# A change to a kernel

A Trainium2 kernel in Tile. Each change is traced through the code before it is run; then its result is given, and at the end why.

## The inputs

From the reference program:

~~~python
kernel_name = 'mk_prb_d4_jaxref_r8_2ae51d'
~~~

The reference program's inputs, by name, type and shape:

~~~text
L0_attn_x: float32 [16, 256, 128]
L0_attn_log_A: float32 [128, 64]
L0_attn_B_param: float32 [128, 64]
L0_attn_C_param: float32 [128, 64]
L0_attn_D_param: float32 [128]
L0_attn_log_dt: float32 [128]
L0_attn_ln_gamma: float32 [128]
L0_attn_ln_beta: float32 [128]
L0_attn_W_out: float32 [128, 128]
L0_attn_b_out: float32 [128]
L0_ffn_ln_scale: float32 [128]
L0_ffn_ln_bias: float32 [128]
L0_ffn_gate_w: float32 [8, 128]
L0_ffn_Wg: float32 [8, 128, 256]
L0_ffn_Wu: float32 [8, 128, 256]
L0_ffn_Wd: float32 [8, 256, 128]
L0_ffn_sWg: float32 [128, 256]
L0_ffn_sWu: float32 [128, 256]
L0_ffn_sWd: float32 [256, 128]
L1_attn_Wq: float32 [128, 128]
L1_attn_Wk: float32 [128, 128]
L1_attn_Wv: float32 [128, 128]
L1_attn_Wo: float32 [128, 128]
L1_attn_bo: float32 [128]
L1_ffn_w_gate: int32 [384, 128]
L1_ffn_w_up: int32 [384, 128]
L1_ffn_w_down: int32 [128, 384]
L2_attn_Wq: float32 [128, 128]
L2_attn_bq: float32 [128]
L2_attn_Wk: float32 [128, 128]
L2_attn_bk: float32 [128]
L2_attn_Wv: float32 [128, 128]
L2_attn_bv: float32 [128]
L2_attn_Wo: float32 [128, 128]
L2_attn_bo: float32 [128]
L2_ffn_w1_w: float32 [512, 128]
L2_ffn_w1_s: float32 [512]
L2_ffn_w2_w: float32 [512, 128]
L2_ffn_w2_s: float32 [512]
L2_ffn_h1_w: float32 [512, 512]
L2_ffn_h1_s: float32 [512]
L2_ffn_h2_w: float32 [512, 512]
L2_ffn_h2_s: float32 [512]
L2_ffn_w3_w: float32 [128, 512]
L2_ffn_w3_s: float32 [128]
L3_attn_Wq: float32 [128, 128]
L3_attn_Wk: float32 [128, 128]
L3_attn_Wv: float32 [128, 128]
L3_attn_Wo: float32 [128, 128]
L3_ffn_cn_w1: float32 [128, 128]
L3_ffn_cn_b1: float32 [128]
L3_ffn_cn_w2: float32 [128, 64]
L3_ffn_cn_b2: float32 [64]
L3_ffn_cn_w3: float32 [64, 32]
L3_ffn_cn_b3: float32 [32]
L3_ffn_cn_w4: float32 [32, 1]
L3_ffn_cn_b4: float32 [1]
L3_ffn_gc_w1: float32 [128, 64]
L3_ffn_gc_b1: float32 [64]
L3_ffn_gc_w2: float32 [64, 32]
L3_ffn_gc_b2: float32 [32]
L3_ffn_gc_w3: float32 [32, 1]
L3_ffn_gc_b3: float32 [1]
L3_ffn_adaptive_range: float32 [1]
~~~

## The kernel

This version passes the check below. Parts that the changes do not touch are left out, as marked.

~~~python
from contextlib import ExitStack, contextmanager
import numpy as np
import concourse.bass as bass
import concourse.tile as tile
from concourse import mybir
from concourse._compat import with_exitstack
F32 = mybir.dt.float32
BF16 = mybir.dt.bfloat16
I32 = mybir.dt.int32
AF = mybir.ActivationFunctionType
ALU = mybir.AluOpType
AX = mybir.AxisListType
PSUM = bass.MemoryType.PSUM
DRAM = bass.MemoryType.DRAM
P = 128
B, S, D = 16, 256, 128
NBLK = 8
NT = 4
E = 8
EPS = 1e-5
ISQ = float(1.0 / np.sqrt(8.0))
NEG = -1e30
HALVES = (range(0, 4), range(4, 8))
SLOTS = 256
TILES = B * S // SLOTS + E - 1
CONST = dict(ident=128, bones=128, twist=128, hmask=2, hone=2, pick=128, after=64, before=64)
CONST0 = dict(fine=16, coarse=16, rank=8, upper=128, fills=8, lower=64, tileno=TILES, rowno=1)
PK0 = dict(log_a=64, bpar=64, cpar=64, log_dt=64, dpar=32, lns=1, lnb=1, gate=8, gamma=1, beta=1, wout=128, bout=128)
PK1 = dict(wq=256, wk=256, wv=128, wo=128)
# ... lines 30 to 36 stand in the diff
    for name, n in spec.items():
        out[name] = slice(at, at + n)
        at += n
    return out, at
@with_exitstack
def program(ctx: ExitStack, tc: tile.TileContext, x, consts, consts0, rows, pk0, w0s, w0e, pk1, pk1i, pk2, pk3, out):
    nc = tc.nc
    cp = ctx.enter_context(tc.tile_pool(name="keep", bufs=1))
    dp = ctx.enter_context(tc.tile_pool(name="dram", bufs=1, space=DRAM))
    psum = {}
    def bank(name):
        return psum["now"].tile([P, 512], F32, tag="ps", name=name)
# ... lines 49 to 51 left out
    def banks(singles, pairs):
        with ExitStack() as st:
            tag = f"{len(psum)}_{singles}"
            psum["now"] = st.enter_context(
                tc.tile_pool(name=f"ps{tag}", bufs=singles, space=PSUM, reuse_waits="tile")
            )
            if pairs:
                psum["pairs"] = st.enter_context(
                    tc.tile_pool(name=f"pp{tag}", bufs=pairs, space=PSUM, reuse_waits="tile")
                )
            psum[tag] = True
            yield
    order = mybir.DependencyInfo(mybir.DependencyClass.NoSync, mybir.DependencyReason.DATA)
    def load(pool, src, spec, name, dt=F32, eng=None, behind=None):
# ... lines 66 to 68 left out
        if behind:
            tc.add_manual_dep(d.ins, behind.ins.name, order, reason="not ahead of it")
        return {k: t[:, s] for k, s in cols.items()}
    X = [cp.tile([P, NT, D], F32, tag=f"x{i}", name=f"x{i}") for i in range(NBLK)]
    xv = x.rearrange("(i n p) d -> i p n d", p=P, n=NT)
    ov = out.rearrange("(i n p) d -> i p n d", p=P, n=NT)
    xin = [nc.sync.dma_start(out=X[0], in_=xv[0])]
    early = ctx.enter_context(ExitStack())
    wp = early.enter_context(tc.tile_pool(name="l0w", bufs=1))
    W0 = load(wp, pk0, PK0, "pk0", eng=nc.scalar)
    W0.update(load(wp, consts0, CONST0, "consts0", eng=nc.scalar))
    C = load(cp, consts, CONST, "consts", eng=nc.scalar)
    for i in range(1, NBLK):
        xin.append(nc.sync.dma_start(out=X[i], in_=xv[i]))
    row = cp.tile([P, 2, D], F32, tag="row", name="row")
    ident = C["ident"]
# ... lines 85 to 87 left out
    xT = [cp.tile([P, 512], F32, tag=f"xT{i}", name=f"xT{i}") for i in range(NBLK)]
    def mm(o, l, r, start=True, stop=True):
        nc.tensor.matmul(o, l, r, start=start, stop=stop)
    def inv_std(pool, mv, n, name):
        v = pool.tile([P, n], F32, tag="rvar", name=f"v_{name}")
        r = pool.tile([P, n], F32, tag="rstd", name=name)
        nc.gpsimd.tensor_tensor(v, mv[:, :, 1], power[:, 0:n], ALU.add)
        nc.gpsimd.tensor_tensor(r, v, power[:, 16 : 16 + n], ALU.pow)
        return r
# ... lines 97 to 101 left out
        for _ in range(3):
# ... lines 103 to 106 left out
    def stats(pool, src, mv, name):
        st = pool.tile([P, NT, 6], F32, tag="bst", name=name)
        for t in range(NT):
            nc.vector.bn_stats(st[:, t, :], src[:, t, :])
            nc.vector.bn_aggr(mv[:, t, :], st[:, t, :])
    def normalise(dst, src, mv, r, at):
        for t in range(NT):
            nc.vector.tensor_scalar(
                dst[:, t, :], src[:, t, :], mv[:, at + t, 0:1], r[:, at + t : at + t + 1],
                ALU.subtract, ALU.mult,
            )
    def transpose4(src, name):
        ps = bank(name)
        for t in range(NT):
            nc.tensor.transpose(ps[:, t * P : (t + 1) * P], src[:, t, :], ident)
        return ps
    negm = []
    for n in range(2):
        t = cp.tile([P, 4, 2, 4, 2, 16], F32, tag=f"negm{n}", name=f"negm{n}")
        nc.gpsimd.memset(t, 0.0)
        negm.append(t)
    vals = []
    for n in range(2):
        t = cp.tile([P, 8, 8, 2, 16], F32, tag=f"vals{n}", name=f"vals{n}")
        nc.gpsimd.memset(t, 0.0)
        for j in range(2):
            nc.gpsimd.memset(t[64 * j : 64 * j + 64, :, :, j, 8:9], 1.0)
        vals.append(t)
    pick, after, before = (cp.tile([P, n], BF16, tag=k, name=k) for k, n in (("pick", 128), ("after", 64), ("before", 64)))
    def norm_steps(pool, blocks, layer, into=None):
        n = len(blocks) * NT
# ... lines 138 to 145 stand in the diff
            yield
            ps = transpose4(t, f"xnT{layer}_{i}")
            nc.scalar.copy(xT[i], ps)
            yield
    with early, banks(8, 0), tc.tile_pool(name="l0", bufs=2) as sp:
        shared = wp.tile([P, 6, 128], F32, tag="shared", name="shared")
        nc.sync.dma_start(out=shared.rearrange("p a b -> p (a b)"), in_=w0s)
        nc.sync.dma_start(out=row, in_=rows)
        W1 = load(cp, pk1, PK1, "pk1", eng=nc.sync)
        ones2 = wp.tile([P, P], F32, tag="ones2", name="ones2")
        nc.vector.memset(ones2, 1.0)
        sync = mybir.DependencyInfo(mybir.DependencyClass.Sync, mybir.DependencyReason.DATA)
        Z = wp.tile([P, 3, B, D], F32, tag="Z", name="Z")
# ... lines 159 to 161 left out
        for hf in range(2):
            XS.append(dp.tile([TILES * SLOTS, D], F32, tag=f"XS{hf}", name=f"XS{hf}"))
            YS.append(dp.tile([TILES * SLOTS, D], F32, tag=f"YS{hf}", name=f"YS{hf}"))
            flat = XS[hf].rearrange("(p n) d -> p n d", p=P)
            n = TILES * SLOTS // P
            fills.append([(flat[:, k : min(k + B, n), :], zero[:, 0 : min(B, n - k), :]) for k in range(0, n, B)])
        HN = NBLK // 2 * NT
        N = NBLK * NT
        scatters = [[], []]
        xn = [wp.tile([P, NT, D], F32, tag=f"xn{i}", name=f"xn{i}") for i in range(NBLK)]
        small = lambda name, hf, *shape: sp.tile([P, *shape], F32, tag=name, name=f"{name}_{hf}")
        V = nc.vector
        mvs, lgs = {}, {}
        def clear(hf):
            for o, i in fills[hf]:
                zeroed[hf].append(nc.sync.dma_start(out=o, in_=i))
        def spread(hf, ns):
            if hf not in mvs:
                mvs[hf] = small("mv0", hf, HN, 2)
            for n in ns:
                stats(sp, X[HALVES[hf][n]], mvs[hf][:, n * NT : (n + 1) * NT, :], f"st0_{hf}{n}")
        def scales(hf):
            mv = mvs[hf]
            v = small("rv0", hf, 2, HN)
            V.tensor_scalar(v[:, 0], mv[:, :, 1], EPS, None, ALU.add)
# ... lines 187 to 197 left out
        def plain(hf, n, by_act):
            i = HALVES[hf][n]
            mv, r, _, off, _, _ = mvs[hf]
# ... lines 201 to 234 left out
        slots = cp.tile([P, 2, 2, HN], I32, tag="slots", name="slots")
        top = [cp.tile([P, N], F32, tag=f"m{k}", name=f"m{k}") for k in range(2)]
        rows_of = wp.tile([P, 2, TILES], I32, tag="rows", name="rows")
        def route(hf):
# ... lines 239 to 241 left out
            wide = lambda a: a.unsqueeze(2).to_broadcast([P, HN, E])
# ... lines 243 to 295 left out
            base = full("base")
# ... lines 297 to 318 left out
        def scatter(hf, n, k):
# ... lines 320 to 325 left out
            for z in zeroed[hf]:
                tc.add_manual_dep(d.ins, z.ins.name, sync, reason="zeros before slots")
# ... lines 328 to 427 left out
        def again(i):
            return wp.tile([P, NT, D], F32, tag=f"xn{i}", name=f"xn1_{i}")
        def shared_expert(i):
# ... lines 431 to 441 left out
            xf = X[i].rearrange("p t d -> p (t d)")
            nc.vector.tensor_tensor(xf, xf, py, ALU.add)
        jobs = [(hf, j) for hf in range(2) for j in range(TILES)]
        live, experts = {}, {}
# ... lines 446 to 468 left out
        def turn_slots(k):
# ... lines 470 to 473 left out
            v["xT"] = sp.tile([P, SLOTS], F32, tag="xsT", name=f"xsT{k}", bufs=3)
# ... lines 475 to 509 left out
        def mixed(i):
            po = bank(f"po0_{i}")
            for t in range(NT):
                mm(po[:, t * P : (t + 1) * P], yT[:, t % 2, 2 * i + t // 2, :], mix, t == 0, t == NT - 1)
            xf = X[i].rearrange("p t d -> p (t d)")
# ... lines 515 to 522 left out
        with tc.manual_schedule(engines=ordered):
# ... lines 524 to 569 left out
        with tc.manual_schedule(engines=ordered):
# ... lines 571 to 589 left out
        with tc.manual_schedule(engines=ordered):
# ... lines 591 to 605 left out
        with tc.manual_schedule(engines=ordered | {mybir.EngineType.Pool}):
# ... lines 607 to 613 left out
            for k in range(NJ):
# ... lines 615 to 629 left out
                if 0 <= n < 12:
                    combine(0, n)
                    if n == 7:
                        norms.append(norm_steps(sp, (0, 1), 1, again))
                    if n == 11:
                        norms.append(norm_steps(sp, (2,), 1, again))
                if norms and next(norms[0], True):
                    norms.pop(0)
            for f in norms:
                for _ in f:
                    pass
        for k, t in (("pick", pick), ("after", after), ("before", before)):
            nc.vector.tensor_copy(t, C[k])
        left = [(0, n) for n in range(12, HN)] + [(1, n) for n in range(HN)]
        for hn in left[:6]:
            fetch_outputs(*hn)
        def rest():
            waiting = left[6:]
            for k in range(0, len(left), 2):
                for hn in left[k : k + 2]:
                    combine(*hn)
                    if waiting:
                        fetch_outputs(*waiting.pop(0))
                yield
                done = left[k + 1]
                if done[1] % NT == NT - 1:
                    yield from norm_steps(fp, (HALVES[done[0]][done[1] // NT],), 1)
    lp = ctx.enter_context(tc.tile_pool(name="late", bufs=1))
    W3 = load(lp, pk3, PK3, "pk3", eng=nc.sync, behind=stored)
    fp = ctx.enter_context(tc.tile_pool(name="work", bufs=2))
    until2 = ctx.enter_context(ExitStack())
    W2 = load(until2.enter_context(tc.tile_pool(name="late2", bufs=1)), pk2, PK2, "pk2", eng=nc.sync, behind=stored)
    def norm_half(blocks, layer, keep=None):
        mv = fp.tile([P, 4 * NT, 2], F32, tag="mv", name=f"mv{layer}_{blocks[0]}")
        for n, i in enumerate(blocks):
            stats(fp, X[i], mv[:, n * NT : (n + 1) * NT, :], f"st{layer}_{i}")
        r = inv_std(fp, mv, 4 * NT, f"r{layer}_{blocks[0]}")
        made = {}
        for n, i in enumerate(blocks):
            t = (keep or fp).tile([P, NT, D], F32, tag=f"xn{i}" if keep else "xn", name=f"xn{layer}_{i}")
            made[i] = t
            normalise(t, X[i], mv, r, n * NT)
# ... lines 672 to 678 stand in the diff
        def project(i):
            name = f"{layer}_{i}"
            t = blk[i] = dict(cx=ap_.tile([P, NT, D], F32, tag="cx", name=f"cx_{name}", bufs=3))
            for k in ("Qp", "Kp"):
                t[k] = ap_.tile([P, 2, 512], F32, tag=k, name=f"{k}_{name}")
            for k in ("Qm", "Km"):
                t[k] = ap_.tile([P, 2, 8, 2, 64], F32, tag=k, name=f"{k}_{name}")
            for T in range(2):
                ps = bank(f"pq{T}_{name}")
                mm(ps, w["wq"][:, T * P : (T + 1) * P], xT[i])
                nc.scalar.copy(t["Qp"][:, T, :], ps)
                for j in range(2):
                    nc.scalar.activation(t["Qm"][:, T, :, j, :], chunks(ps), AF.Copy, scale=C["hmask"][:, j : j + 1])
                yield
            for T in range(2):
                ps = bank(f"pk{T}_{name}")
                mm(ps, w["wk"][:, T * P : (T + 1) * P], xT[i])
                nc.scalar.copy(t["Kp"][:, T, :], ps)
                for j in range(2):
                    nc.vector.tensor_scalar(
                        t["Km"][:, T, :, j, :], chunks(t["Kp"][:, T, :]), C["hmask"][:, j : j + 1],
                        C["hone"][:, j : j + 1], ALU.mult, ALU.add,
                    )
                yield
            ps = bank(f"pv_{name}")
            for c in range(8):
                for j in range(2):
                    mm(
                        ps[64 * j : 64 * j + 64, c * 64 : (c + 1) * 64],
                        xT[i][:, c * 64 : (c + 1) * 64], w["wv"][:, 64 * j : 64 * j + 64],
                    )
            for j in range(2):
                r = slice(64 * j, 64 * j + 64)
                nc.scalar.copy(vals[i % 2][r, :, :, j, 0:8], ps[r].rearrange("p (c h k) -> p c h k", c=8, h=8))
            yield
        def score(tiles, lhs, rhs, parts, wide, cut, mask):
            for T in range(2):
                for c, at, k0, k1 in parts:
                    for g in range(4):
                        r = slice(32 * g, 32 * g + 32)
                        o = T * wide + at
# ... lines 720 to 733 left out
        def maxima(i, bl, step):
# ... lines 735 to 744 left out
            wide = 128 if step == 2 else 256
# ... lines 746 to 778 left out
        def weights(i, bl, step):
# ... lines 780 to 786 left out
            wide = 128 if step == 2 else 256
            E = t["E", bl, step] = ap_.tile([P, 4, 2 * wide], F32, tag=f"E{step}", name=f"E{step}_{name}", bufs=1)
# ... lines 789 to 792 left out
            for n in range(2):
                nc.scalar.activation(E[:, 2 * n : 2 * n + 2, :], se[n][:, :, 0 : 2 * wide], AF.Exp, scale=ISQ)
                if late:
                    for _, at in parts:
                        d = E.rearrange("p g (t q) -> p g t q", t=2)[:, 2 * n : 2 * n + 2, :, at : at + 64]
                        for j in range(2):
                            r = slice(64 * j, 64 * j + 64)
                            nc.gpsimd.affine_select(
                                out=d[r], in_=d[r], pattern=[[0, 2], [0, 2], [1, 64]], compare_op=ALU.is_ge, fill=0.0,
                                base=0, channel_multiplier=-1,
                            )
        def context(i, bl):
            t, name = blk[i], f"{layer}_{i}_{bl}"
            ps = bank(f"av_{name}")
            for n, (c, step, at, wide) in enumerate(((0, 0, 0, 256), (1, 1, 64, 256), (3, 1, 0, 256), (2, 2, 0, 128))):
                nq = 256 - 64 * c
                for T in range(2):
                    for g in range(4):
                        mm(
                            ps[32 * g : 32 * g + 32, (T + 1) * S - nq : (T + 1) * S],
                            vals[i % 2][:, 4 * bl + c, 4 * T + g].rearrange("p j k -> p (j k)"),
                            t["E", bl, step][:, g, T * wide + at : T * wide + at + nq], n == 0 and T == 0, n == 3 and T == 1,
                        )
            cu = t["cu", bl] = ap_.tile([P, 2, S], F32, tag="cu", name=f"cu_{name}")
            nc.scalar.copy(cu, ps.rearrange("p (t q) -> p t q", t=2))
        def divide(i, bl):
            t, name = blk[i], f"{layer}_{i}_{bl}"
            ps = bank(f"cu_{name}")
            for c in range(2):
                for T in range(2):
                    nc.tensor.transpose(
                        ps[:, (2 * c + T) * P : (2 * c + T + 1) * P], t["cu", bl][:, T, c * P : (c + 1) * P], ident
                    )
            p3 = ps.rearrange("p (h k) -> p h k", k=16)
            rd = ap_.tile([P, 32, 1], F32, tag="rd", name=f"rd_{name}")
            nc.vector.reciprocal(rd, p3[:, :, 8:9])
            nc.vector.tensor_tensor(
                t["cx"][:, 2 * bl : 2 * bl + 2, :].rearrange("p c (h k) -> p (c h) k", k=8), p3[:, :, 0:8],
                rd.to_broadcast([P, 32, 8]), ALU.mult,
            )
        def turn(i):
            name = f"{layer}_{i}"
            ps = transpose4(blk[i]["cx"], f"cxT_{name}")
            cT[i] = kp_.tile([P, 512], F32, tag="cT", name=f"cT_{name}", bufs=keep)
            nc.scalar.copy(cT[i], ps)
        seqs = [(i, bl) for i in blocks for bl in range(2)]
# ... lines 839 to 844 stand in the diff
                now, last, old = (seqs[k] if 0 <= k < len(seqs) else None for k in (s, s - 1, s - 2))
                if now and now[1] == 0 and now[0] != blocks[-1]:
                    coming = project(blocks[blocks.index(now[0]) + 1])
                for step in range(3):
                    if now:
# ... lines 850 to 855 stand in the diff
                        if turns:
                            turn(turns.pop())
                    elif step > 0:
                        next(coming, None)
                    if dense:
                        dense(s, 2 * step, cT)
                    if last:
                        weights(*last, step)
                    if old and step == (1 if late else 0):
                        divide(*old)
                        if old[1] == 1:
                            turns.append(old[0])
                    if step == 0:
                        next(coming, None)
                    if dense:
                        dense(s, 2 * step + 1, cT)
                if now:
                    shift(*now)
                if s < 3:
                    next(beside, None)
                if dense:
                    dense(s, 6, cT)
            for i in turns:
                turn(i)
            if dense:
                dense(len(seqs) + 2, 6, cT)
        return cT
    with tc.tile_pool(name="l1w", bufs=1) as wp:
        I1 = load(wp, pk1i, PK1I, "pk1i", dt=I32)
# ... lines 885 to 890 left out
        def gate(i, c):
            ps = bank(f"g1_{i}_{c}")
            mm(ps, F1["gate"][:, c * P : (c + 1) * P], xT[i])
            t = hs[i, c] = wp.tile([P, 512], F32, tag="h", name=f"h1_{i}_{c}", bufs=4)
            nc.scalar.activation(t, ps, AF.Tanh, scale=0.5)
            hs[i, c] = (t, ps)
        def up(i, c):
            t, g = hs[i, c]
            nc.vector.scalar_tensor_tensor(t, t, 1.0, g, ALU.add, ALU.mult)
            ps = bank(f"u1_{i}_{c}")
            mm(ps, F1["up"][:, c * P : (c + 1) * P], xT[i])
            nc.vector.tensor_tensor(t, t, ps, ALU.mult)
            hs[i, c] = t
        def down(i, cT):
            po = bank(f"po1_{i}")
            for t in range(NT):
                ot, ts_ = po[:, t * P : (t + 1) * P], slice(t * P, (t + 1) * P)
                for c in range(3):
                    mm(ot, hs[i, c][:, ts_], F1["down"][:, c * P : (c + 1) * P], c == 0, False)
                mm(ot, cT[i][:, ts_], W1["wo"], False, True)
            xf = X[i].rearrange("p t d -> p (t d)")
            nc.vector.tensor_tensor(xf, xf, po, ALU.add)
            nc.vector.tensor_tensor(X[i], X[i], row[:, 0].unsqueeze(1).to_broadcast([P, NT, D]), ALU.add)
        def dense(s, gap, cT):
            i, odd = s // 2 - 1, s % 2
            if s == 2 and gap == 0:
                whole()
            if 0 <= i < NBLK and (gap, odd) in ((2, 0), (2, 1)):
                gate(i, odd)
            if 0 <= i < NBLK and (gap, odd) in ((3, 0), (3, 1)):
                up(i, odd)
                if odd:
                    gate(i, 2)
            if 0 <= i < NBLK and (gap, odd) == (6, 1):
                up(i, 2)
            if (gap, odd) == (6, 0) and i >= 1:
# ... lines 927 to 939 stand in the diff
            w3, W2["w3"].rearrange("p (c o) -> p c o", c=4), W2["s3"].unsqueeze(1).to_broadcast([P, 4, 128]), ALU.mult
        )
        def window(i):
            qkv = []
            for n in ("q", "k", "v"):
                ps = bank(f"p{n}2_{i}")
                mm(ps, W2["w" + n], xT[i])
                t = sp.tile([P, 2, S], F32, tag=n + "2", name=f"{n}2_{i}")
                nc.scalar.activation(t.rearrange("p b s -> p (b s)"), ps, AF.Identity, bias=W2["b" + n])
                qkv.append(t)
            yield
            q, k, v = qkv
            sc = []
            for j in range(3):
                pr = sp.tile([P, 2, S], F32, tag="pr2", name=f"pr2_{i}_{j}", bufs=3)
                nc.gpsimd.tensor_tensor(pr[:, :, j:], q[:, :, j:], k[:, :, 0 : S - j], ALU.mult)
                ps = bank(f"s2_{i}_{j}").rearrange("p (b s) -> p b s", b=2)
                for b in range(2):
                    mm(ps[:, b, j:], C["bones"], pr[:, b, j:])
                sc.append(ps)
            m = sp.tile([P, 2, S], F32, tag="m2", name=f"m2_{i}")
# ... lines 961 to 963 left out
            den = sp.tile([P, 2, S], F32, tag="den2", name=f"den2_{i}")
            y = sp.tile([P, 2, S], F32, tag="y2", name=f"y2_{i}")
            for j in range(3):
                e = den if j == 0 else sp.tile([P, 2, S], F32, tag="e2", name=f"e2_{i}_{j}")
                nc.vector.tensor_tensor(e[:, :, j:], sc[j][:, :, j:], m[:, :, j:], ALU.subtract)
                nc.scalar.activation(e[:, :, j:], e[:, :, j:], AF.Exp, scale=ISQ)
                if j == 0:
                    nc.gpsimd.tensor_tensor(y, e, v, ALU.mult)
                else:
                    ev = sp.tile([P, 2, S], F32, tag="ev2", name=f"ev2_{i}_{j}")
                    nc.gpsimd.tensor_tensor(ev[:, :, j:], e[:, :, j:], v[:, :, 0 : S - j], ALU.mult)
                    nc.vector.tensor_tensor(y[:, :, j:], y[:, :, j:], ev[:, :, j:], ALU.add)
                    nc.vector.tensor_tensor(den[:, :, j:], den[:, :, j:], e[:, :, j:], ALU.add)
            nc.vector.reciprocal(den, den)
# ... lines 978 to 992 stand in the diff
                    mm(pb, W2["w2"][:, c * P : (c + 1) * P], xT[i])
                    nc.scalar.activation(h0[:, c, :], pa, AF.Silu, scale=W2["s1"][:, c : c + 1])
                    nc.vector.scalar_tensor_tensor(
                        h0[:, c, :], pb, W2["s2"][:, c : c + 1], h0[:, c, :], ALU.mult, ALU.mult
                    )
                yT = next(steps)
                prev = h0
# ... lines 1000 to 1011 stand in the diff
                nc.vector.tensor_tensor(X[i], X[i], row[:, 1].unsqueeze(1).to_broadcast([P, NT, D]), ALU.add)
                for t in range(NT):
                    ot, ts_ = po[:, t * P : (t + 1) * P], slice(t * P, (t + 1) * P)
                    mm(ot, yT[:, ts_], W2["wo"], True, False)
                    for c in range(4):
                        mm(ot, prev[:, c, ts_], w3[:, c, :], False, c == 3)
# ... lines 1018 to 1211 stand in the diff
    for name, a in parts.items():
        a = np.asarray(a)
        out[: a.shape[0], cols[name]] = a
    return out
def constants():
    i = np.arange(P)
    twist = np.zeros((P, P), np.float32)
    for to, of, sign in ((0, 64, 1), (32, 96, -1), (64, 0, -1), (96, 32, 1)):
        twist[of + np.arange(32), to + np.arange(32)] = sign
    slot, odd = i % 16, (i // 16) % 2
    own = odd[:, None] == np.arange(2)[None, :]
    return pack(CONST, dict(
        ident=np.eye(P),
        bones=(i[:, None] // 8 == i[None, :] // 8),
        twist=twist,
# ... lines 1227 to 1229 left out
        after=np.where(np.arange(64)[None, :] > (i % 64)[:, None], NEG, 0.0),
        before=np.where(np.arange(64)[None, :] < (i % 64)[:, None], NEG, 0.0),
    )), pack(CONST0, dict(
        fine=np.broadcast_to(15 - np.arange(16), (P, 16)),
        coarse=np.broadcast_to(240 - 16 * np.arange(16), (P, 16)),
        rank=np.broadcast_to(8 - np.arange(8), (P, 8)),
        upper=i[:, None] < i[None, :],
        fills=np.broadcast_to(SLOTS * np.arange(8), (P, 8)),
        lower=np.broadcast_to((np.arange(E)[None, :] < np.arange(E)[:, None]).reshape(1, -1), (P, E * E)),
        tileno=np.broadcast_to(np.arange(TILES), (P, TILES)),
        rowno=i[:, None],
    ))
def per_partition(v, rows=P):
    return np.asarray(v).reshape(-1, rows).T
def across(v, n=P):
    v = np.asarray(v).reshape(1, -1)
    return np.broadcast_to(v, (n, v.shape[1]))
def chunked(w):
    w = np.asarray(w)
    return w.reshape(-1, P, w.shape[1]).transpose(1, 0, 2).reshape(P, -1)
def paired(w):
    return np.asarray(w).reshape(P, 8, 2, 8).transpose(0, 2, 1, 3).reshape(P, 128)
def states(a):
    return np.asarray(a).reshape(2, 64, 64).transpose(0, 2, 1).reshape(P, 64)
def direct(d):
    out = np.zeros((4, 32, 2, 16), np.float32)
    out[:, 15] = np.asarray(d).reshape(2, 16, 4).transpose(2, 0, 1)
    return out.reshape(P, 32)
def headed(w):
# ... lines 1259 to 1269 stand in the diff
    a1 = {k[8:]: a for k, a in v.items() if k.startswith("L1_attn_")}
    f1 = {k[7:]: a for k, a in v.items() if k.startswith("L1_ffn_")}
    a2 = {k[8:]: a for k, a in v.items() if k.startswith("L2_attn_")}
    f2 = {k[7:]: a for k, a in v.items() if k.startswith("L2_ffn_")}
    a3 = {k[8:]: a for k, a in v.items() if k.startswith("L3_attn_")}
    f3 = {k[7:]: a for k, a in v.items() if k.startswith("L3_ffn_")}
    ex = np.zeros((P, E + 1, 6, 128), np.float32)
    for e in range(E + 1):
        g, u, d = (f0["sWg"], f0["sWu"], f0["sWd"]) if e == 0 else (f0["Wg"][e - 1], f0["Wu"][e - 1], f0["Wd"][e - 1])
        ex[:, e, 0:2] = np.asarray(g).reshape(P, 2, 128)
        ex[:, e, 2:4] = np.asarray(u).reshape(P, 2, 128)
        ex[:, e, 4:6] = np.asarray(d).reshape(2, P, 128).transpose(1, 0, 2)
    rows = np.stack([across(b) for b in (a1["bo"], a2["bo"])], 1)
    col = lambda b: np.asarray(b).reshape(-1, 1)
    consts, consts0 = constants()
    return {
        "x": np.asarray(a0["x"]).reshape(B * S, D),
# ... lines 1287 to 1289 left out
        "pk0": pack(PK0, dict(
            log_a=states(a0["log_A"]), bpar=states(a0["B_param"]), cpar=states(a0["C_param"]),
            log_dt=states(np.broadcast_to(col(a0["log_dt"]), (P, 64))), dpar=direct(a0["D_param"]), lns=col(f0["ln_scale"]), lnb=col(f0["ln_bias"]), gate=np.asarray(f0["gate_w"]).T,
            gamma=col(a0["ln_gamma"]), beta=col(a0["ln_beta"]), wout=np.asarray(a0["W_out"]).T,
            bout=across(a0["b_out"]),
        )),
        "w0s": ex[:, 0].reshape(P, -1),
        "w0e": ex[:, 1:].transpose(1, 0, 2, 3).reshape(E * P, -1),
        "pk1": pack(PK1, dict(wq=headed(a1["Wq"]), wk=headed(a1["Wk"]), wv=paired(a1["Wv"]), wo=a1["Wo"])),
        "pk1i": pack(PK1I, dict(
            gate=np.asarray(f1["w_gate"]).T, up=np.asarray(f1["w_up"]).T, down=chunked(np.asarray(f1["w_down"]).T),
        ), np.int32),
        "pk2": pack(PK2, dict(
            wq=np.asarray(a2["Wq"]).T, wk=np.asarray(a2["Wk"]).T, wv=np.asarray(a2["Wv"]).T, wo=np.asarray(a2["Wo"]).T,
            bq=col(a2["bq"]), bk=col(a2["bk"]), bv=col(a2["bv"]),
            s1=per_partition(f2["w1_s"]), s2=per_partition(f2["w2_s"]), t1=per_partition(f2["h1_s"]),
            t2=per_partition(f2["h2_s"]), s3=across(f2["w3_s"]),
            w1=np.asarray(f2["w1_w"]).T, w2=np.asarray(f2["w2_w"]).T,
            h1=chunked(np.asarray(f2["h1_w"]).T), h2=chunked(np.asarray(f2["h2_w"]).T), w3=chunked(np.asarray(f2["w3_w"]).T),
        )),
        "pk3": pack(PK3, dict(
# ... lines 1311 to 1317 stand in the diff
        )),
    }
def kernel(**inputs):
    import concourse.bacc as bacc
    from concourse.bass_utils import run_bass_kernel_spmd
    nc = bacc.Bacc("TRN2", target_bir_lowering=False, num_devices=1)
    arrays, args = {}, []
    for name, a in layout(inputs).items():
        a = np.ascontiguousarray(a)
        arrays[f"in_{name}"] = a
        args.append(nc.dram_tensor(f"in_{name}", a.shape, mybir.dt.from_np(a.dtype), kind="ExternalInput").ap())
    args.append(nc.dram_tensor("out_0", (B * S, D), F32, kind="ExternalOutput").ap())
# ... lines 1330 to 1332 left out
    return r.results[0]["out_0"].reshape(B, S, D)
~~~

## The check

Each version is built for the chip and then run in the instruction-level simulator with its race detector on. The run must end, and the outputs must be finite and agree with the reference within bounds. A version can fail by a data race, a semaphore race, a deadlock, NaN or inf, wrong values, a read of memory that it has not written, or a refusal by the build. The simulator fills memory that was never written with NaN and refuses most reads of bytes that still belong to an earlier tile. Tile gives a tile its slot at its first write; tiles of one tag take their slots in the order in which the code first writes them, while other ready work may be reordered; a deadlock over slots is found when the kernel is built.

## Change 1, to the kernel above

~~~diff
--- before.py
+++ after.py
@@ -30,7 +30,7 @@
 PK1I = dict(gate=384, up=384, down=384)
 PK2 = dict(wq=128, wk=128, wv=128, wo=128, bq=1, bk=1, bv=1, s1=4, s2=4, t1=4, t2=4, s3=128,
            w1=512, w2=512, h1=2048, h2=2048, w3=512)
-PK3 = dict(wq=256, wk=256, wv=128, wo=128, c1=128, c2=64, c3=32, c4=128, cd=4, g1=64, g2=32, g3=128,
+PK3 = dict(wq=256, wk=256, wv=128, wo=128, c1=128, c2=64, c3=32, c4=128, g1=64, g2=32, g3=128,
            cb1=1, cb2=1, cb3=1, cb4=1, gb1=1, gb2=1, gb3=1, ar=1)
 def columns(spec):
     at, out = 0, {}
@@ -138,8 +138,9 @@
         mv = pool.tile([P, n, 2], F32, tag="mvs", name=f"mv{layer}_{blocks[0]}")
         for k, i in enumerate(blocks):
             stats(pool, X[i], mv[:, k * NT : (k + 1) * NT, :], f"st{layer}_{i}")
-            yield
-        r = inv_std(pool, mv, n, f"r{layer}_{blocks[0]}")
+            if i == blocks[-1]:
+                r = inv_std(pool, mv, n, f"r{layer}_{blocks[0]}")
+            yield
         for k, i in enumerate(blocks):
             t = into(i) if into else pool.tile([P, NT, D], F32, tag="xn", name=f"xn{layer}_{i}")
             normalise(t, X[i], mv, r, k * NT)
@@ -672,7 +673,7 @@
             ps = transpose4(t, f"xnT{layer}_{i}")
             nc.scalar.copy(xT[i], ps)
         return made
-    def attention(ap_, kp_, blocks, w, layer, beside=iter(()), dense=None, keep=NBLK):
+    def attention(ap_, kp_, blocks, w, layer, beside=iter(()), dense=None, keep=2, early=()):
         cT, blk = {}, {}
         chunks = lambda a: a.rearrange("p (c k) -> p c k", c=8)
         halves = lambda a: a.rearrange("p (t c) -> p t c", t=2)
@@ -839,6 +840,8 @@
         with tc.manual_schedule(engines={mybir.EngineType.PE, mybir.EngineType.Activation, mybir.EngineType.DVE}):
             for _ in project(blocks[0]):
                 pass
+            for _ in early:
+                pass
             coming = iter(())
             turns = []
             for s in range(len(seqs) + 2):
@@ -850,6 +853,8 @@
                         maxima(*now, step)
                     if step < 2:
                         next(beside, None)
+                    if dense and step == 0:
+                        dense(s, -1, cT)
                     if step == 0 and old:
                         context(*old)
                     if step == 2 and s % 2 == 0:
@@ -927,13 +932,84 @@
                 down(i - 1, cT)
         with banks(2, 3), tc.tile_pool(name="l1a", bufs=2) as sp:
             attention(sp, wp, range(NBLK), W1, 1, rest(), dense, 2)
-    xn3p = ctx.enter_context(tc.tile_pool(name="l3n", bufs=1, side="right"))
-    xn3 = {}
-    def kept(i):
-        t = xn3[i] = (xn3p if i in HALVES[0] else fp).tile(
-            [P, NT, D], F32, tag=f"xn{i}" if i in HALVES[0] else "xn", name=f"xn3_{i}"
-        )
-        return t
+    np_ = ctx.enter_context(tc.tile_pool(name="net", bufs=1, side="right"))
+    hb4, hg3, c2, ar2 = (np_.tile([P, 1], F32, tag=k, name=k) for k in ("hb4", "hg3", "gain", "ar2"))
+    for t, k, f in ((hb4, "cb4", 0.5), (hg3, "gb3", 0.5), (c2, "ar", 0.3), (ar2, "ar", 2.0)):
+        nc.vector.tensor_scalar(t, W3[k], f, None, ALU.mult)
+    coupled = {}
+    def coupling(p, keep):
+        two = (2 * p, 2 * p + 1)
+        base = np_.tile([P, 4], F32, tag=f"base{p}", name=f"base{p}")
+        gx = np_.tile([P, 4], F32, tag="gx", name=f"gx{p}")
+        for cyc in range(3):
+            x = xT if cyc == 0 else coupled
+            h1 = []
+            for i in two:
+                ps = bank(f"c1_{i}_{cyc}")
+                mm(ps, W3["c1"], x[i])
+                h1.append(np_.tile([P, 512], F32, tag="c1", name=f"c1_{i}_{cyc}", bufs=2))
+                nc.scalar.activation(h1[-1], ps, AF.Gelu, bias=W3["cb1"])
+            if cyc == 0:
+                for n, i in enumerate(two):
+                    nc.vector.tensor_reduce(
+                        gx[:, 2 * n : 2 * n + 2], xT[i].rearrange("p (b s) -> p b s", b=2), AX.X, ALU.add
+                    )
+                nc.vector.tensor_scalar(gx, gx, 1.0 / S, None, ALU.mult)
+            yield
+            ps = bank(f"c2_{p}_{cyc}")
+            for n in range(2):
+                mm(ps[64 * n : 64 * n + 64], W3["c2"], h1[n])
+            h2 = np_.tile([P, 512], F32, tag="c2", name=f"c2_{p}_{cyc}")
+            nc.scalar.activation(h2, ps, AF.Gelu, bias=W3["cb2"])
+            if cyc == 0:
+                ps = bank(f"gc1_{p}")
+                mm(ps[0:64, 0:4], W3["g1"], gx)
+                g1 = np_.tile([64, 4], F32, tag="g1", name=f"g1_{p}")
+                nc.scalar.activation(g1, ps[0:64, 0:4], AF.Gelu, bias=W3["gb1"][0:64])
+            yield
+            ps = bank(f"c3_{p}_{cyc}")
+            for n in range(2):
+                r = slice(64 * n, 64 * n + 64)
+                mm(ps[32 * n : 32 * n + 32], W3["c3"][r], h2[r])
+            h3 = np_.tile([64, 512], F32, tag="c3", name=f"c3_{p}_{cyc}")
+            nc.scalar.activation(h3, ps[0:64], AF.Gelu, bias=W3["cb3"][0:64])
+            if cyc == 0:
+                ps = bank(f"gc2_{p}")
+                mm(ps[0:32, 0:4], W3["g2"][0:64], g1)
+                g2 = np_.tile([32, 4], F32, tag="g2", name=f"g2_{p}")
+                nc.scalar.activation(g2, ps[0:32, 0:4], AF.Gelu, bias=W3["gb2"][0:32])
+            yield
+            cs = []
+            for n, i in enumerate(two):
+                r = slice(32 * n, 32 * n + 32)
+                ps = bank(f"c4_{i}_{cyc}")
+                mm(ps, W3["c4"][r], h3[r])
+                c = np_.tile([P, 2, S], F32, tag="c4", name=f"c4_{i}_{cyc}", bufs=2)
+                nc.scalar.activation(c.rearrange("p b s -> p (b s)"), ps, AF.Tanh, bias=hb4, scale=0.5)
+                cs.append(c)
+            if cyc == 0:
+                ps = bank(f"gc3_{p}")
+                mm(ps[:, 0:4], W3["g3"][0:32], g2)
+                nc.scalar.activation(base, ps[:, 0:4], AF.Tanh, bias=hg3, scale=0.5)
+                nc.vector.tensor_scalar(base, base, 0.35, 0.35 + 0.15 - 0.5, ALU.mult, ALU.add)
+                nc.vector.tensor_scalar(base, base, ar2, 0.1, ALU.mult, ALU.add)
+            yield
+            for n, i in enumerate(two):
+                c = cs[n]
+                ps = bank(f"tw_{i}_{cyc}")
+                mm(ps, C["twist"], x[i])
+                for b in range(2):
+                    k = 2 * n + b
+                    nc.vector.tensor_scalar(c[:, b], c[:, b], c2, base[:, k : k + 1], ALU.mult, ALU.add)
+                c = c.rearrange("p b s -> p (b s)")
+                nc.vector.tensor_tensor(c, c, ps, ALU.mult)
+                if cyc == 0:
+                    y = keep.tile([P, 512], F32, tag=f"y{i}", name=f"y{i}")
+                else:
+                    y = coupled[i]
+                nc.vector.tensor_tensor(y, x[i], c, ALU.add)
+                coupled[i] = y
+            yield
     with banks(8, 0), tc.tile_pool(name="l2w", bufs=1) as wp, tc.tile_pool(name="l2", bufs=2) as sp:
         w3 = wp.tile([P, 4, 128], F32, tag="w3s", name="w3s")
         nc.vector.tensor_tensor(
@@ -978,15 +1054,17 @@
             yT = sp.tile([P, 512], F32, tag="yT2", name=f"yT2_{i}")
             nc.vector.tensor_tensor(yT, y.rearrange("p b s -> p (b s)"), den.rearrange("p b s -> p (b s)"), ALU.mult)
             yield yT
-        ahead = iter(())
+        ahead, net = iter(()), iter(())
         for blocks in HALVES:
             norm_half(blocks, 2)
             for i in blocks:
                 if i > 0:
-                    ahead = norm_steps(fp, (i - 1,), 3, kept)
+                    ahead = norm_steps(fp, (i - 1,), 3)
+                if i in (3, 5, 7):
+                    net = coupling((i - 3) // 2, np_)
                 steps = window(i)
                 next(steps)
-                h0 = sp.tile([P, 4, 512], F32, tag="h0", name=f"h0_{i}")
+                h0 = sp.tile([P, 4, 512], F32, tag="hid", name=f"h0_{i}", bufs=4)
                 for c in range(4):
                     pa, pb = bank(f"a2_{i}_{c}"), bank(f"b2_{i}_{c}")
                     mm(pa, W2["w1"][:, c * P : (c + 1) * P], xT[i])
@@ -1000,12 +1078,14 @@
                 for wn, sn in (("h1", "t1"), ("h2", "t2")):
                     for _ in range(2):
                         next(ahead, None)
-                    hn = sp.tile([P, 4, 512], F32, tag=wn, name=f"{wn}_{i}")
+                    hn = sp.tile([P, 4, 512], F32, tag="hid", name=f"{wn}_{i}", bufs=4)
                     wv = W2[wn].rearrange("p (c o) -> p c o", c=4)
                     for c in range(4):
                         ps = bank(f"{wn}_{i}_{c}")
                         for kc in range(4):
                             mm(ps, wv[:, kc, c * P : (c + 1) * P], prev[:, kc, :], kc == 0, kc == 3)
+                            if kc == 3 or kc == 1 and i == NBLK - 1:
+                                next(net, None)
                         nc.scalar.activation(hn[:, c, :], ps, AF.Gelu, scale=W2[sn][:, c : c + 1])
                     prev = hn
                 po = bank(f"po2_{i}")
@@ -1018,194 +1098,26 @@
                 xf = X[i].rearrange("p t d -> p (t d)")
                 nc.vector.tensor_tensor(xf, xf, po, ALU.add)
     until2.close()
-    with tc.tile_pool(name="l3w", bufs=1) as wp:
-        hb4 = wp.tile([P, 1], F32, tag="hb4", name="hb4")
-        nc.vector.tensor_scalar(hb4, W3["cb4"], 0.5, None, ALU.mult)
-        hg3 = wp.tile([P, 1], F32, tag="hg3", name="hg3")
-        nc.vector.tensor_scalar(hg3, W3["gb3"], 0.5, None, ALU.mult)
-        c2 = wp.tile([P, 1], F32, tag="c2", name="c2")
-        nc.vector.tensor_scalar(c2, W3["ar"], 0.3, None, ALU.mult)
-        ar2 = wp.tile([P, 1], F32, tag="ar2", name="ar2")
-        nc.vector.tensor_scalar(ar2, W3["ar"], 2.0, None, ALU.mult)
-        with banks(2, 3), tc.tile_pool(name="l3a", bufs=2) as sp:
-            gx = wp.tile([P, B], F32, tag="gx", name="gx")
-            def means():
-                yield from norm_steps(fp, (NBLK - 1,), 3, kept)
-                for i in range(NBLK):
-                    nc.vector.tensor_reduce(
-                        gx[:, 2 * i : 2 * i + 2], xT[i].rearrange("p (b s) -> p b s", b=2), AX.X, ALU.add
-                    )
-                    yield
-                nc.vector.tensor_scalar(gx, gx, 1.0 / S, None, ALU.mult)
-                yield
-            cTs = attention(sp, wp, range(NBLK), W3, 3, means())
-        with banks(4, 0), tc.tile_pool(name="l3t", bufs=4, space=PSUM, reuse_waits="tile") as tp, \
-                tc.tile_pool(name="l3", bufs=2, reuse_waits="tile") as sp:
-            base = wp.tile([P, B], F32, tag="base", name="base")
-            def context_net():
-                ps = bank("gc1")
-                mm(ps[0:64, 0:B], W3["g1"], gx)
-                g1 = sp.tile([64, B], F32, tag="g1", name="g1")
-                nc.scalar.activation(g1, ps[0:64, 0:B], AF.Gelu, bias=W3["gb1"][0:64])
-                ps = bank("gc2")
-                mm(ps[0:32, 0:B], W3["g2"][0:64], g1)
-                g2 = sp.tile([32, B], F32, tag="g2", name="g2")
-                nc.scalar.activation(g2, ps[0:32, 0:B], AF.Gelu, bias=W3["gb2"][0:32])
-                ps = bank("gc3")
-                mm(ps[:, 0:B], W3["g3"][0:32], g2)
-                nc.scalar.activation(base, ps[:, 0:B], AF.Tanh, bias=hg3, scale=0.5)
-                nc.vector.tensor_scalar(base, base, 0.35, 0.35 + 0.15 - 0.5, ALU.mult, ALU.add)
-                nc.vector.tensor_scalar(base, base, ar2, 0.1, ALU.mult, ALU.add)
-            h1, h2, h3, tws, olds = {}, {}, {}, {}, {}
-            turn = [None, None]
-            def first(hf, cyc, ns):
-                for n in ns:
-                    i = HALVES[hf][n]
-                    ps = bank(f"c1_{i}_{cyc}")
-                    mm(ps, W3["c1"], xT[i])
-                    h1[i] = sp.tile([P, 512], F32, tag="c1", name=f"c1_{i}_{cyc}", bufs=8)
-                    nc.scalar.activation(h1[i], ps, AF.Gelu, bias=W3["cb1"])
-            def second(hf, cyc):
-                for p in range(2):
-                    ps = bank(f"c2_{hf}{p}_{cyc}")
-                    for n in range(2):
-                        mm(ps[64 * n : 64 * n + 64], W3["c2"], h1[HALVES[hf][2 * p + n]])
-                    h2[hf, p] = sp.tile([P, 512], F32, tag="c2", name=f"c2_{hf}{p}_{cyc}", bufs=4)
-                    nc.scalar.activation(h2[hf, p], ps, AF.Gelu, bias=W3["cb2"])
-            def third(hf, cyc):
-                ps = bank(f"c3_{hf}_{cyc}")
-                for n in range(4):
-                    r = slice(64 * (n % 2), 64 * (n % 2) + 64)
-                    mm(ps[32 * n : 32 * n + 32], W3["c3"][r], h2[hf, n // 2][r])
-                h3[hf] = sp.tile([P, 512], F32, tag="c3", name=f"c3_{hf}_{cyc}", bufs=3)
-                nc.scalar.activation(h3[hf], ps, AF.Gelu, bias=W3["cb3"])
-            def columns_of(hf, cyc):
-                ps = bank(f"cd_{hf}_{cyc}")
-                for t in range(NT):
-                    mm(ps[:, 4 * t : 4 * t + 4], h3[hf][:, t * P : (t + 1) * P], W3["cd"])
-                c = sp.tile([P, 2, 2, 4], F32, tag="cc", name=f"cc_{hf}_{cyc}", bufs=4)
-                nc.scalar.activation(c.rearrange("p b t n -> p (b t n)"), ps[:, 0:16], AF.Tanh, bias=hb4, scale=0.5)
-                of = base[:, 8 * hf : 8 * hf + 8].rearrange("p (n b) -> p b n", b=2)
-                V = nc.vector
-                for b in range(2):
-                    V.scalar_tensor_tensor(
-                        c[:, b], c[:, b], c2, of[:, b].unsqueeze(1).to_broadcast([P, 2, 4]), ALU.mult, ALU.add
-                    )
-                if cyc == 0 or hf == 1:
-                    turn[hf] = (None, c)
-                    return
-                a, b = (sp.tile([P, 2, 2, 4], F32, tag=k, name=f"{k}_{hf}_{cyc}", bufs=4) for k in "ab")
-                pa, pb = turn[hf]
-                V.tensor_tensor(a, pb, c, ALU.mult)
-                if pa is None:
-                    V.tensor_scalar(a, a, -1.0, 1.0, ALU.mult, ALU.add)
-                    V.tensor_tensor(b, pb, c, ALU.add)
-                else:
-                    V.tensor_tensor(a, pa, a, ALU.subtract)
-                    V.tensor_tensor(b, pa, c, ALU.mult)
-                    V.tensor_tensor(b, b, pb, ALU.add)
-                turn[hf] = (a, b)
-            def twists(hf, cyc):
-                for n, i in enumerate(HALVES[hf]):
-                    ps = tws[i] = tp.tile([P, 512], F32, tag="tw", name=f"tw_{i}_{cyc}")
-                    mm(ps, C["twist"], xT[i])
-                    for b in range(2):
-                        v = slice(b * S, (b + 1) * S)
-                        nc.vector.scalar_tensor_tensor(
-                            xT[i][:, v], ps[:, v], base[:, 2 * i + b : 2 * i + b + 1], xT[i][:, v], ALU.mult, ALU.add
-                        )
-            def fourth(hf, cyc):
-                for n, i in enumerate(HALVES[hf]):
-                    r = slice(32 * n, 32 * n + 32)
-                    ps = bank(f"c4_{i}_{cyc}")
-                    mm(ps, W3["c4"][r], h3[hf][r])
-                    c = sp.tile([P, 512], F32, tag="c4", name=f"c4_{i}_{cyc}", bufs=4)
-                    nc.scalar.activation(c, ps, AF.Tanh, bias=hb4, scale=0.5)
-                    nc.vector.scalar_tensor_tensor(c, c, c2, tws[i], ALU.mult, ALU.mult)
-                    (nc.gpsimd, nc.vector)[n % 2].tensor_tensor(xT[i], xT[i], c, ALU.add)
-            def attended(hf):
-                for i in HALVES[hf]:
-                    po = tp.tile([P, 512], F32, tag="tw", name=f"po3_{i}")
-                    for t in range(NT):
-                        ts_ = slice(t * P, (t + 1) * P)
-                        mm(po[:, ts_], cTs[i][:, ts_], W3["wo"], True, hf == 0)
-                        if hf == 1:
-                            mm(po[:, ts_], xT[i][:, ts_], ident, False, True)
-                    xf = X[i].rearrange("p t d -> p (t d)")
-                    nc.vector.tensor_tensor(xf, xf, po, ALU.add)
-            col = lambda v, n: v.rearrange("p b t n -> p (b t) n")[:, :, n]
-            def finish_first():
-                a, b = turn[0]
-                nb = sp.tile([P, 2, 2, 4], F32, tag="nb", name="nb")
-                nc.vector.tensor_scalar(nb, b, -1.0, None, ALU.mult)
-                for n, i in enumerate(HALVES[0]):
-                    x, y = X[i], xn3[i]
-                    wide = lambda v, k: col(v, n).unsqueeze(2).to_broadcast([P, NT, k])
-                    quarter = lambda v, k: v[:, :, 32 * k : 32 * k + 32]
-                    m = sp.tile([P, NT, D], F32, tag="m", name=f"m_{i}", bufs=4)
-                    for k, of, v in ((0, 2, b), (1, 3, nb), (2, 0, nb), (3, 1, b)):
-                        nc.gpsimd.tensor_tensor(quarter(m, k), quarter(y, of), wide(v, 32), ALU.mult)
-                    nc.gpsimd.tensor_tensor(y, y, wide(a, D), ALU.mult)
-                    nc.vector.tensor_tensor(x, x, y, ALU.add)
-                    nc.vector.tensor_tensor(x, x, m, ALU.add)
-                    nc.sync.dma_start(out=ov[i], in_=x)
-            last = {}
-            def turn_second():
-                for i in HALVES[1]:
-                    ps = last[i] = tp.tile([P, 512], F32, tag="tw", name=f"tx3_{i}")
-                    for t in range(NT):
-                        mm(ps[:, t * P : (t + 1) * P], xT[i][:, t * P : (t + 1) * P], C["twist"])
-            def finish_second():
-                for n, i in enumerate(HALVES[1]):
-                    x = X[i]
-                    for t in range(NT):
-                        nc.vector.scalar_tensor_tensor(
-                            x[:, t], last[i][:, t * P : (t + 1) * P], col(turn[1][1], n)[:, t : t + 1], x[:, t],
-                            ALU.mult, ALU.add,
-                        )
-                    nc.sync.dma_start(out=ov[i], in_=x)
-            engines = {mybir.EngineType.PE, mybir.EngineType.Activation, mybir.EngineType.DVE, mybir.EngineType.Pool}
-            with tc.manual_schedule(engines=engines):
-                first(0, 0, range(0, 2))
-                context_net()
-                first(0, 0, range(2, 4))
-                attended(0)
-                second(0, 0)
-                twists(0, 0)
-                first(1, 0, range(0, 2))
-                third(0, 0)
-                first(1, 0, range(2, 4))
-                fourth(0, 0)
-                second(1, 0)
-                columns_of(0, 0)
-                twists(1, 0)
-                for cyc in (1, 2):
-                    first(0, cyc, range(0, 2))
-                    third(1, cyc - 1)
-                    first(0, cyc, range(2, 4))
-                    fourth(1, cyc - 1)
-                    second(0, cyc)
-                    columns_of(1, cyc - 1)
-                    if cyc == 1:
-                        twists(0, cyc)
-                    else:
-                        attended(1)
-                    first(1, cyc, range(0, 2))
-                    third(0, cyc)
-                    first(1, cyc, range(2, 4))
-                    if cyc == 1:
-                        fourth(0, cyc)
-                        second(1, cyc)
-                        columns_of(0, cyc)
-                        twists(1, cyc)
-                    else:
-                        columns_of(0, cyc)
-                        second(1, cyc)
-                        finish_first()
-                turn_second()
-                third(1, 2)
-                columns_of(1, 2)
-                finish_second()
+    with banks(2, 3), tc.tile_pool(name="l3w", bufs=1) as wp, tc.tile_pool(name="l3a", bufs=2) as sp:
+        net = coupling(NBLK // 2 - 1, wp)
+        def output(i, cT):
+            po = bank(f"po3_{i}")
+            for t in range(NT):
+                ts_ = slice(t * P, (t + 1) * P)
+                mm(po[:, ts_], cT[i][:, ts_], W3["wo"], True, False)
+                mm(po[:, ts_], coupled[i][:, ts_], ident, False, True)
+            xf = X[i].rearrange("p t d -> p (t d)")
+            nc.vector.tensor_tensor(xf, xf, po, ALU.add)
+            nc.sync.dma_start(out=ov[i], in_=X[i])
+        def between(s, gap, cT):
+            if s == 0:
+                for _ in range(2):
+                    next(net, None)
+            if gap == 2 and s % 2 == 1 and s >= 5:
+                output((s - 5) // 2, cT)
+            if s == 2 * NBLK + 2:
+                output(NBLK - 1, cT)
+        attention(sp, wp, range(NBLK), W3, 3, dense=between, early=norm_steps(fp, (NBLK - 1,), 3))
 def pack(spec, parts, dtype=np.float32):
     cols, n = columns(spec)
     out = np.zeros((P, n), dtype)
@@ -1259,11 +1171,6 @@
     out = np.zeros((P, 16, 16), np.float32)
     out[:, :, 0:8] = np.asarray(w).reshape(P, 16, 8)
     return out.reshape(P, 256)
-def apart(w):
-    out = np.zeros((4, 32, 4), np.float32)
-    for j in range(4):
-        out[j, :, j] = np.asarray(w).reshape(32)
-    return out.reshape(P, 4)
 def layout(v):
     a0 = {k[8:]: a for k, a in v.items() if k.startswith("L0_attn_")}
     f0 = {k[7:]: a for k, a in v.items() if k.startswith("L0_ffn_")}
@@ -1311,7 +1218,7 @@
             wq=headed(np.asarray(a3["Wq"]).T), wk=headed(np.asarray(a3["Wk"]).T), wv=paired(np.asarray(a3["Wv"]).T),
             wo=np.asarray(a3["Wo"]).T,
             c1=f3["cn_w1"], c2=f3["cn_w2"], c3=np.tile(np.asarray(f3["cn_w3"]), (2, 1)),
-            c4=np.tile(np.broadcast_to(np.asarray(f3["cn_w4"]), (32, P)), (4, 1)), cd=apart(f3["cn_w4"]),
+            c4=np.tile(np.broadcast_to(np.asarray(f3["cn_w4"]), (32, P)), (4, 1)),
             g1=f3["gc_w1"], g2=f3["gc_w2"], g3=np.broadcast_to(np.asarray(f3["gc_w3"]), (32, P)),
             cb1=col(f3["cn_b1"]), cb2=np.tile(col(f3["cn_b2"]), (2, 1)), cb3=np.tile(col(f3["cn_b3"]), (4, 1)), cb4=across(f3["cn_b4"]),
             gb1=col(f3["gc_b1"]), gb2=col(f3["gc_b2"]), gb3=across(f3["gc_b3"]), ar=across(f3["adaptive_range"]),
~~~

### Trace

1. Hunks in order.
   - `PK3` drops `cd`.
   - `norm_steps` moves `inv_std` ahead of the last statistics `yield`.
   - `attention` takes `keep=2` and `early=()`, and drains `early` after `project(blocks[0])`.
   - A call `dense(s, -1, cT)` is added at step 0.
   - `xn3p`/`kept` give way to pool `net` (`np_`) and the generator `coupling`.
   - Layer 2 starts `coupling` at blocks 3, 5 and 7, merges `h0`/`h1`/`h2` under tag `hid` with 4 buffers, and calls `next(net, None)` inside the matmul loops.
   - The old layer 3 is replaced by `output`, `between` and one `attention` call.
   - `apart` and `cd=` leave the layout.

2. `cd`: does a reader remain? The only uses were `W3["cd"]` in `columns_of`, the spec entry and `cd=apart(...)`. All three are gone together, so the columns still agree.

3. `norm_steps`: is `r` bound, and does the yield count hold? With one block the order is stats, `inv_std`, yield, normalise, yield, transpose and copy, yield. That is 3 yields, as before. With (0,1), `r` is made after block 1's stats and before any `normalise`. The Pool instructions come earlier in code order but still after the `bn_aggr` calls they read, so even under the schedule with Pool ordered the wait points backward.

4. Layer 1 now sees gap -1. Its `dense` tests `gap == 0` with `s == 2`, then (2,·), (3,·), (6,1) and (6,0). None matches -1, so layer 1 is unchanged there. It already passed `keep` as 2.

5. Coupling trip counts. `coupling` yields 5 times per cycle over 3 cycles, 15 in all.
   - Blocks 3 and 4: `kc == 3` fires 4 times per weight, over two weights, which is 8 per block and 16 for the pair.
   - Blocks 5 and 6: 16 again.
   - Block 7: `kc == 3 or kc == 1 and i == NBLK - 1` fires twice per `c`, giving 16.
   - Pair 3: at `s == 0` the gaps are -1, 0 to 5, and 6, so 8 calls of two `next` each give 16.

   Every generator finishes before its successor replaces `net`.

6. Are the `xT` inputs the layer-3 ones? Block i drives `norm_steps(fp, (i - 1,), 3)` with 2×2 = 4 `next` calls against 3 yields, so `xT[i-1]` is complete at the end of block i.
   - Pair 0 starts at i=3: `xT[0]` and `xT[1]` were made at i=1 and 2.
   - Pair 1 starts at i=5: `xT[2]` and `xT[3]` come from i=3 and 4.
   - Pair 2 starts at i=7: `xT[4]` and `xT[5]` come from i=5 and 6.
   - `norm_half(HALVES[1], 2)` at i=4 rewrites only `xT[4..7]`, and pair 0 reads only 0 and 1.
   - Pair 3 needs `xT[6]` (i=7) and `xT[7]` (`early`, before s=0).

   `coupled` lives in separate `y{i}` tiles, so `attention` still projects the unmodified `xT`.

7. Arithmetic and shapes of one cycle.
   - c1: [128,128] by [128,512].
   - c2: output partitions 64n..64n+63, both halves written before the activation of `ps`.
   - c3: rows 64n of `h2`, outputs 0-31 and 32-63; `h3` is [64,512] and the activation reads `ps[0:64]`, all written.
   - c4: `W3["c4"][r]` with `h3[r]`, r = 0-31 and 32-63, so both operands start in the same quadrant.
   - Context net: `gx` [128,4] is filled in columns 2n, 2n+1; `g1` is [64,4], `g2` [32,4], `base` [128,4]. Column k=2n+b matches `gx`.

   The result is x + (tanh·`c2` + base)·twist(x). In cycles 0 and 1 the old code did the same in two additions, with `h1` likewise taken before the update. `c2` names the [P,1] tile tagged `gain`; `h2` uses tag `c2`, so the tag is not shared.

8. Do the two c3 matmuls collide? They come from row tiles 0 and 64 into one bank but in quadrants 0 and 1. The Trainium skill's PSUM page quotes a vendor rule against different row tiles accessing one bank at once, while its measured error is for one bank × quadrant. The removed `third` issued exactly this n=0, n=1 pair among its four, and that version passed this check. The new form adds no same-quadrant overlap.

9. PSUM in layer 2. `next(net)` runs while `ps` of `h1`/`h2` is open, at kc=1 even mid-accumulation. Could a start flag clear its bits? Net matmuls take another `bank(...)`, hence another bank. Net's longest stage uses 3 banks beside the open one, below 8, so the open tile need not be released first. `sc` banks were consumed by `yT = next(steps)` earlier.

10. PSUM in layer 3: `banks(2, 3)` gives two singles plus three pair tiles. Under the fixed PE/ACT/DVE order every `coupling` bank is read right after its matmul (c1: mm, act, mm, act; tw: mm, then the multiply) before the next is needed. `output` likewise uses one bank with an immediate add. `context`, `divide`, `turn` and `project` hold none across a `dense` point. Lines 720-778 are left out, but the -1 point sits directly before `context`, which itself asks for a bank. Slot waits therefore point backward in code.

11. SBUF tags. `hid`, 4 buffers: `h1_{i+1}` takes `h0_i`'s slot, whose readers precede it. `c1` and `c4` have 2 buffers, two tiles per cycle, and earlier readers are issued before the next cycle's writers. `c2`, `c3`, `gx`, `g1` and `g2` are single, with the same order.

12. Space in layer 2: `hid` is 32768 against 49152 before, saving 16384. `net` holds c1 4096, c2 2048, c3 2048, c4 4096, y0-y5 12288, i.e. 24576, against 8192 for `xn3p`. Net growth is only the small tiles, some hundred bytes. The printed tiles sum near 203 KB, against about 212,800 usable. In layer 3, `net` plus `cT` 4096 and y6/y7 4096 replaces layer 1's W2 (25164), `I1`, `h` 8192 and `cT` 4096 beside the same attention pool, so it is below layer 1's total.

13. Output order: `cT[i]` is made by `turn(i)` at s=2i+4, step 2; `output(i)` runs at s=2i+5, gap 2. First: i=0, turn at 4, output at 5. Middle: i=3, turn at 10, output at 11. i=6: 16 and 17. i=7: `for i in turns` after the loop, then `dense(18, 6)` meets `s == 2 * NBLK + 2`. `cT[i+2]` is written at 2i+8, after its slot's reader, so `keep=2` suffices. Each block is output once.

14. Accumulation in `output`: each t does start=True with `wo`, then False with `ident`. The next t's start clears the bank's bits but only after the former pair has finished, and its data stays. `coupled[6]` and `coupled[7]` were finished at s=0. The store reads `X[i]` after the add, and no later write to `X[i]` exists.

15. Forecast: no fault was met. The riskiest access is pair 3's read of `xT[7]` and the two-bank rotation it runs in. The first is closed by `for _ in early:` ahead of the loop, the second by each bank being consumed in its own stage. The left-out score lines leave a small remainder. A pass is expected.

Verdict before the run: it passes the check (chance of passing: 88 in 100).

### Result

The version passed the check. It also gave the right result on a Trainium2 chip.

## Why change 1 passed

A near version deadlocked:

~~~text
DeadlockException: Deadlock detected!
Tile xn2_5_7905 (needed by I-7906, InstTensorScalarPtr from kernel.py::114) is waiting for a slot of tag 'xn' of pool 'work' (bufs=2); all of that tag's slots are held by xn2_4_7894, xn3_2_7693.
Tile c2_0_0_7726 (needed by I-7727, InstActivation from kernel.py::963) is waiting for a slot of tag 'c2' of pool 'net' (bufs=1); all of that tag's slots are held by c2_6996.
If the tiles on a line above must be live at the same time, raise bufs= for their tag or give some of them another tag.
  line 1237, in kernel: with tile.TileContext(nc) as tc:
~~~

From that version to this one:

~~~diff
--- before.py
+++ after.py
@@ -934,5 +934,5 @@
             attention(sp, wp, range(NBLK), W1, 1, rest(), dense, 2)
     np_ = ctx.enter_context(tc.tile_pool(name="net", bufs=1, side="right"))
-    hb4, hg3, c2, ar2 = (np_.tile([P, 1], F32, tag=k, name=k) for k in ("hb4", "hg3", "c2", "ar2"))
+    hb4, hg3, c2, ar2 = (np_.tile([P, 1], F32, tag=k, name=k) for k in ("hb4", "hg3", "gain", "ar2"))
     for t, k, f in ((hb4, "cb4", 0.5), (hg3, "gb3", 0.5), (c2, "ar", 0.3), (ar2, "ar", 2.0)):
         nc.vector.tensor_scalar(t, W3[k], f, None, ALU.mult)
~~~

The place most easily broken is the tag of the `[P, 1]` scale tile `c2`. It lives in pool `net` (`bufs=1`), and every cycle of `coupling` reads it in `nc.vector.tensor_scalar(c[:, b], c[:, b], c2, base[:, k : k + 1], ...)`. The same generator first writes `h2` under `tag="c2"` in that pool. In this version the scale tile is tagged `gain`, so `h2` has its own slot.

The near version tagged the scale tile `c2`. Its message says `c2_0_0_7726`, needed by an `InstActivation`, waits for tag `c2` of pool `net`, held by `c2_6996`. That holder is the scale tile. Its release needs its last read, in the last cycle of the last pair. That read needs `c`, which comes from `h3`, which comes from the `h2` that cannot get the slot. The cycle closes on the first `h2`.

The `xn` line (`xn2_5_7905` waiting on `xn2_4_7894` and `xn3_2_7693`) is likely a consequence of the same stall further on in the code, because the `next(net, None)` calls put coupling work between the layer-2 matmuls. The retag alone removed both.

The deciding rule comes from the message and the check's slot rule: tiles of one tag share its slots, and a tile still to be read holds its slot.

The trace in hindsight. The forecast was right. Step 7 decided it: "`c2` names the [P,1] tile tagged `gain`; `h2` uses tag `c2`, so the tag is not shared". That is the one difference from the near version. The final step ranks `xT[7]` and the bank rotation as riskier, though the run points to the tag.

Recounted: 15 yields against 16 `next` calls for each pair, 24576 bytes for the large `net` tiles, and outputs at s = 5, 7, 9, 11, 13, 15, 17 and 18.

The pass settles the doubts about slots, space and PSUM rotation that steps 10 and 12 left on lines not printed. The chip run gave the right result with the two c3 matmuls of step 8, which rested partly on the earlier passing code.

To carry over. When a generator that allocates tiles is added to a `bufs=1` pool, compare its tags with those of every long-lived tile in that pool, by tag string and not by variable name. A constant read to the end must share a tag of one slot with nothing first written between its own write and its last read on which that last read depends.
